# A change to a kernel

A Trainium2 kernel in raw Bass. Each change is traced through the code before it is run; then its result is given, and at the end why.

## The kernel

This version passes the check below. Parts that the changes do not touch are left out, as marked.

~~~python
from contextlib import ExitStack
import concourse.bass as bass
from concourse import mybir
ALU = mybir.AluOpType
ACT = mybir.ActivationFunctionType
F32 = mybir.dt.float32
I32 = mybir.dt.int32
U32 = mybir.dt.uint32
X = mybir.AxisListType.X
P = 128
EPS = 1e-5
NEG = -1e30
PAD = -3e38
STAGES = 9
RING = 3
GROUP = 6
PER_STEP = 3
EXPERTS_PER_STEP = 2
def decoder_layer_program(nc, x, ctx, q_mask, Wq, Wk, Wv, Wo, bo, gamma, beta, Ws, W, w, xb, Wcw, bcw,
                          Wcb, bcb, gate_w, gate_b, w1, b1, w2, b2, wg, bg, w3, b3, out):
    B, L, D = x.shape
    T = ctx.shape[1]
    E, _, FF = w1.shape
    C = L // P
    FC = FF // P
    STEPS = E // EXPERTS_PER_STEP
    FIRST = T - STEPS * PER_STEP * GROUP
    Q4 = 4
    QT = -(-T // Q4)
    QW = P // Q4
    TP = Q4 * QT
    GROUPS = 1 + STEPS * PER_STEP
    assert D == P and L == C * P and 0 < FIRST <= GROUP and T % Q4 == 1 and QT <= QW
    LN = {}
    for kind in [(k, b) for b in range(B) for k in ("in", "attn", "x")] + [("ffn", b) for b in range(B)]:
        LN[kind] = len(LN)
    XB, WX, WCW, WCB = 3 * E * FC, 3 * E * FC + 1, 3 * E * FC + 2, 3 * E * FC + 3
    NROWS = 3 * E * FC + 4
    with ExitStack() as stack:
        def sb(name, shape, dt=F32):
            return stack.enter_context(nc.sbuf_tensor(name, shape, dt))
        def sem(name):
            return stack.enter_context(nc.semaphore(name))
        bank = [stack.enter_context(nc.psum_tensor(f"bank{i}", [P, 512], F32)) for i in range(8)]
        x_sb = sb("x_sb", [P, B * C, D])
        ctx_sb = sb("ctx_sb", [T, B, D])
        mask_i = sb("mask_i", [P, B, T], I32)
        wqkvo = sb("wqkvo", [P, 4, D])
# ... lines 49 to 62 left out
        cols = sb("cols", [P, NROWS])
        ctxT = sb("ctxT", [P, B * T])
        WvT = sb("WvT", [P, P])
        WvWo = sb("WvWo", [P, P])
        txtT = sb("txtT", [P, B * T])
# ... lines 68 to 88 left out
        AT = sb("AT", [P, B, P])
        Cm = sb("Cm", [P, B, P])
        res = sb("res", [P, B, C, D])
        nrm = sb("nrm", [P, B, C, D])
        x1 = sb("x1", [P, B, C, D])
        h1 = sb("h1", [P, B, C, D])
        h1T = sb("h1T", [P, B, L])
        FT = sb("FT", [P, B, L])
        pre = sb("pre", [P, RING, GROUP, L])
        tanh_out = sb("tanh_out", [P, RING, GROUP, L])
        rhoT = sb("rhoT", [P, L])
        rho = sb("rho", [P, C, Q4, QT])
        rmax = sb("rmax", [P, C])
        att = sb("att", [P, 3, C, TP])
        sums = sb("sums", [P, 3, C])
        rden = sb("rden", [P, C])
# ... lines 105 to 125 left out
        attn_w_in, ctx_in, rows_in, ln_rows_in, xw_in, small_in = (
            sem(n) for n in ("attn_w_in", "ctx_in", "rows_in", "ln_rows_in", "xw_in", "small_in"))
        expert_w_in = [sem(f"expert_w_in{h}") for h in range(EXPERTS_PER_STEP)]
        out_stored = sem("out_stored")
        zeroed, ident_ready, consts_ready, rstd_ready, pool_rows = (
# ... lines 131 to 133 left out
        v = {n: sem("v_" + n) for n in (
            "cols", "WvT", "WvWo", "txt", "h0", "neg_kmax", "neg_qmax", "kE", "AT", "C", "h1", "added",
            "exp_in", "wsbs_pre", "h2", "dtop", "we", "weT", "z", "acc", "acc_start")}
        a = {n: sem("a_" + n) for n in (
            "h0T", "kexp", "qexp", "qET", "h1T", "FT", "rhoT", "tanh", "att", "wsbs", "h2T", "etop", "x2b", "silu")}
        t = {n: sem("t_" + n) for n in (
            "cols", "WvWo", "txt", "h0T", "q", "k", "kE", "qET", "AT", "C", "out", "h1T", "FT", "rhoT",
            "rho", "h2T", "gate", "weT", "b3", "x12", "g", "y")}
        block = stack.enter_context(nc.Block())
        def text_group(b, step, j):
            if step is None:
                return b * T, FIRST, 0, GROUPS * b
            return b * T + FIRST + (step * PER_STEP + j) * GROUP, GROUP, (1 + j) % RING, \
                GROUPS * b + 1 + step * PER_STEP + j
        def positive(value):
            return not (isinstance(value, int) and value <= 0)
        attention_banks = [bank[0:4], bank[4:7] + [bank[3]]]
        end_bank = [bank[6], bank[7]]
        def expert_no(b, step, j):
            return E * b + step * EXPERTS_PER_STEP + j
        @block.sync
        def _(sp):
# ... lines 156 to 158 left out
            for i, m in enumerate((Wq, Wk, Wv, Wo)):
                sp.dma_start(wqkvo[:, i, :], m).then_inc(attn_w_in, 16)
            for i, m in enumerate((bo, gamma, beta)):
                sp.dma_start(ln_rows[:, i, :], m.rearrange("(o d) -> o d", o=1).broadcast_to([P, D]))\
# ... lines 163 to 165 left out
            def load_expert(e, h):
# ... lines 167 to 170 left out
                sp.dma_start(w3_sb[:, h, :, :], w3[e].rearrange("(k p) f -> p k f", p=P))\
                    .then_inc(expert_w_in[h], 16)
            for h in range(EXPERTS_PER_STEP):
                load_expert(h, h)
            for b in range(B):
                with sp.Fori(1 if b == 0 else 0, STEPS) as step:
                    for h in range(EXPERTS_PER_STEP):
                        sp.wait_ge(t["y"], expert_no(b, step, h) - 1)
                        load_expert(step * EXPERTS_PER_STEP + h, h)
                sp.wait_ge(v["acc"], E * (b + 1))
                sp.dma_start(out[b].rearrange("(c p) d -> p c d", p=P), acc[:, b, :, :])\
                    .then_inc(out_stored, 16)
            sp.wait_ge(out_stored, 16 * B)
        @block.gpsimd
        def _(pool):
            nc.gpsimd.memset(ident[:], 0.0).then_inc(zeroed, 1)
# ... lines 187 to 216 left out
        def _(act):
# ... lines 218 to 225 left out
            act.dma_start(rows[WCB:WCB + 1, :], Wcb).then_inc(rows_in, 16)
            act.dma_start(ctx_sb[:], ctx.rearrange("b t d -> t b d")).then_inc(ctx_in, 16)
            act.dma_start(mask_i[:], q_mask.rearrange("(o b) t -> o b t", o=1).broadcast_to([P, B, T]))\
                .then_inc(small_in, 16)
            act.dma_start(small[:, 0:E], gate_b.rearrange("(o e) -> o e", o=1).broadcast_to([P, E]))\
                .then_inc(small_in, 16)
            act.dma_start(small[:, E:E + 1], bcw.rearrange("(o e) -> o e", o=1).broadcast_to([P, 1]))\
                .then_inc(small_in, 16)
            act.dma_start(small[:, E + 1:E + 2], bcb.rearrange("(o e) -> o e", o=1).broadcast_to([P, 1]))\
                .then_inc(small_in, 16)
            act.dma_start(gate_sb[:], gate_w).then_inc(small_in, 16)
            act.dma_start(b3_sb[:], b3).then_inc(small_in, 16)
            def attention(b, stage):
                A, Q, K, M = attention_banks[b]
                if stage == 1:
                    act.wait_ge(t["h0T"], b + 1)
                    nc.scalar.copy(h0T[:, b, :], A[:, :]).then_inc(a["h0T"], 1)
                if stage == 2:
                    act.wait_ge(t["k"], b + 1)
                    act.wait_ge(v["neg_kmax"], b + 1)
                    nc.scalar.activation(kET[:, b, :], K[:, :], ACT.Exp, bias=neg_kmax[:, b:b + 1],
                                         accum_out=ksum[:, b:b + 1]).then_inc(a["kexp"], 1)
                    act.wait_ge(v["neg_qmax"], b + 1)
                    for c in range(C):
                        nc.scalar.activation(qE[:, b, c, :], Q[:, c * P:(c + 1) * P], ACT.Exp,
                                             bias=neg_qmax[:, b, c:c + 1],
                                             accum_out=qsum[:, b, c:c + 1]).then_inc(a["qexp"], 1)
                if stage == 3:
                    act.wait_ge(t["qET"], b + 1)
                    nc.scalar.copy(qET[:, b, :], Q[:, :]).then_inc(a["qET"], 1)
                if stage == 8:
                    act.wait_ge(t["h1T"], b + 1)
                    nc.scalar.copy(h1T[:, b, :], M[:, :]).then_inc(a["h1T"], 1)
                    act.wait_ge(t["FT"], b + 1)
                    nc.scalar.activation(FT[:, b, :], A[:, :], ACT.Identity, bias=cols[:, XB:XB + 1])\
                        .then_inc(a["FT"], 1)
            def tanh_group(b, step, j):
                _, n, slot, g = text_group(b, step, j)
                act.wait_ge(v["added"], g + 1)
                used = g if step is None else g - RING + 1
                if not (isinstance(used, int) and used <= 0):
                    act.wait_ge(t["rho"], used)
                nc.scalar.activation(tanh_out[:, slot, 0:n, :], pre[:, slot, 0:n, :], ACT.Tanh)\
                    .then_inc(a["tanh"], 1)
            def cross_end(b, stage):
                if stage == 0:
                    act.wait_ge(t["rho"], GROUPS * (b + 1))
                    nc.scalar.copy(rhoT[:], bank[7][:, :]).then_inc(a["rhoT"], 1)
                if stage == 1:
                    act.wait_ge(v["exp_in"], b + 1)
                    nc.scalar.activation(att[:, 0, :, :], rho[:].rearrange("p c q i -> p c (q i)"),
                                         ACT.Exp).then_inc(a["att"], 1)
                    act.wait_ge(v["wsbs_pre"], b + 1)
                    nc.scalar.activation(wsbs[:, 0, :], wsbs_pre[:, 0, :], ACT.Tanh, bias=small[:, E:E + 1])
                    nc.scalar.activation(wsbs[:, 1, :], wsbs_pre[:, 1, :], ACT.Tanh,
                                         bias=small[:, E + 1:E + 2]).then_inc(a["wsbs"], 1)
                if stage == 3:
                    act.wait_ge(t["h2T"], b + 1)
                    nc.scalar.copy(h2T[:, b, :], end_bank[b][:, :]).then_inc(a["h2T"], 1)
                if stage == 4:
                    act.wait_ge(v["dtop"], b + 1)
                    nc.scalar.activation(etop[:], dtop[:], ACT.Exp).then_inc(a["etop"], 1)
            def gate_half(b, step, h):
                n = expert_no(b, step, h)
                for c in range(FC):
                    act.wait_ge(t["x12"], FC * n + c + 1)
                    if positive(FC * (n - 1) + c + 1):
                        act.wait_ge(v["z"], FC * (n - 1) + c + 1)
                    e = step * EXPERTS_PER_STEP + h
                    nc.scalar.activation(x2b[:, c, :], bank[2 * c + 1][:, :], ACT.Identity,
                                         bias=cols[:, bass.ds(E * FC + FC * e + c, 1)]).then_inc(a["x2b"], 1)
            def silu_half(b, step, h):
                n = expert_no(b, step, h)
                e = step * EXPERTS_PER_STEP + h
                for c in range(FC):
                    act.wait_ge(t["g"], FC * n + c + 1)
                    nc.scalar.activation(s[:, c, :], bank[4 + c][:, :], ACT.Silu,
                                         bias=cols[:, bass.ds(2 * E * FC + FC * e + c, 1)])\
                        .then_inc(a["silu"], 1)
            def experts(b, step, groups=0):
                for h in range(EXPERTS_PER_STEP):
                    gate_half(b, step, h)
                    if groups:
                        tanh_group(b + 1, step + 1, h)
                    silu_half(b, step, h)
                for j in range(EXPERTS_PER_STEP, groups):
                    tanh_group(b + 1, step + 1, j)
            act.wait_ge(v["cols"], 1)
            act.wait_ge(small_in, 16 * 6)
            for stage in range(STAGES):
                attention(0, stage)
            for g in range(GROUPS):
                tanh_group(0, *((g - 1) // PER_STEP, (g - 1) % PER_STEP) if g else (None, 0))
                attention(1, g)
            tanh_group(1, None, 0)
            cross_end(0, 0)
            tanh_group(1, 0, 0)
            cross_end(0, 1)
            tanh_group(1, 0, 1)
            cross_end(0, 3)
            cross_end(0, 4)
            tanh_group(1, 0, 2)
            experts(0, 0, PER_STEP)
            with act.Fori(1, STEPS - 1) as step:
                experts(0, step, PER_STEP)
            gate_half(0, STEPS - 1, 0)
            silu_half(0, STEPS - 1, 0)
            cross_end(1, 0)
            gate_half(0, STEPS - 1, 1)
            cross_end(1, 1)
            silu_half(0, STEPS - 1, 1)
            cross_end(1, 3)
            gate_half(1, 0, 0)
            silu_half(1, 0, 0)
            cross_end(1, 4)
            gate_half(1, 0, 1)
            silu_half(1, 0, 1)
            with act.Fori(1, STEPS) as step:
                experts(1, step)
        @block.tensor
        def _(pe):
            def transposed(out_ap, in_ap, k):
                return nc.tensor.transpose(out_ap, in_ap, ident[0:k, 0:k])
            def attention(b, stage):
                A, Q, K, M = attention_banks[b]
                if stage == 1:
                    pe.wait_ge(v["h0"], b + 1)
                    for c in range(C):
                        mm = transposed(A[:, c * P:(c + 1) * P], h0[:, b, c, :], P)
                    mm.then_inc(t["h0T"], 1)
                    pe.wait_ge(a["h0T"], b + 1)
                    nc.tensor.matmul(K[:, :], wqkvo[:, 1, :], h0T[:, b, :], start=True, stop=True)\
                        .then_inc(t["k"], 1)
                    for c in range(C):
                        mm = nc.tensor.matmul(Q[:, c * P:(c + 1) * P], h0T[:, b, c * P:(c + 1) * P],
                                              wqkvo[:, 0, :], start=True, stop=True)
                    mm.then_inc(t["q"], 1)
                if stage == 3:
                    pe.wait_ge(a["kexp"], b + 1)
                    for c in range(C):
                        mm = transposed(A[:, c * P:(c + 1) * P], kET[:, b, c * P:(c + 1) * P], P)
                    mm.then_inc(t["kE"], 1)
                    pe.wait_ge(a["qexp"], C * (b + 1))
                    for c in range(C):
                        mm = transposed(Q[:, c * P:(c + 1) * P], qE[:, b, c, :], P)
                    mm.then_inc(t["qET"], 1)
                if stage == 4:
                    pe.wait_ge(v["kE"], b + 1)
                    for c in range(C):
                        mm = nc.tensor.matmul(K[:, 0:P], h0[:, b, c, :], kE[:, b, c, :],
                                              start=(c == 0), stop=(c == C - 1))
                    mm.then_inc(t["AT"], 1)
                    pe.wait_ge(v["AT"], b + 1)
                    nc.tensor.matmul(K[:, P:2 * P], AT[:, b, :], WvWo[:], start=True, stop=True)\
                        .then_inc(t["C"], 1)
                if stage == 5:
                    pe.wait_ge(a["qET"], b + 1)
                    pe.wait_ge(v["C"], b + 1)
                    for c in range(C):
                        mm = nc.tensor.matmul(A[:, c * P:(c + 1) * P], qET[:, b, c * P:(c + 1) * P],
                                              Cm[:, b, :], start=True, stop=True)
                    mm.then_inc(t["out"], 1)
                if stage == 8:
                    pe.wait_ge(v["h1"], b + 1)
                    for c in range(C):
                        mm = transposed(M[:, c * P:(c + 1) * P], h1[:, b, c, :], P)
                    mm.then_inc(t["h1T"], 1)
                    pe.wait_ge(a["h1T"], b + 1)
                    nc.tensor.matmul(A[:, :], xw[:, 1, :], h1T[:, b, :], start=True, stop=True)\
                        .then_inc(t["FT"], 1)
            def score_group(b, step, j):
                t0, n, slot, g = text_group(b, step, j)
                pe.wait_ge(a["tanh"], g + 1)
                if b and step is None:
                    pe.wait_ge(a["rhoT"], b)
                for i in range(n):
                    q, row = (t0 - b * T + i) % Q4, (t0 - b * T + i) // Q4
                    mm = nc.tensor.matmul(bank[7][q * QW:(q + 1) * QW, :],
                                          w_pad[:, QW - 1 - row:2 * QW - 1 - row],
                                          tanh_out[:, slot, i, :], start=(row == 0),
                                          stop=(t0 - b * T + i + Q4 >= T))
                mm.then_inc(t["rho"], 1)
            def cross_end(b, stage):
                R = end_bank[b]
                if stage == 0:
                    pe.wait_ge(a["rhoT"], b + 1)
                    for c in range(C):
                        mm = transposed(R[:, c * P:(c + 1) * P], rhoT[:, c * P:(c + 1) * P], P)
                    mm.then_inc(t["rhoT"], 1)
                if stage == 3:
                    pe.wait_ge(v["h2"], b + 1)
                    for c in range(C):
                        mm = transposed(R[:, c * P:(c + 1) * P], h2[:, c, :], P)
                    mm.then_inc(t["h2T"], 1)
                    pe.wait_ge(a["h2T"], b + 1)
                    for c in range(C):
                        mm = nc.tensor.matmul(R[:, c * E:(c + 1) * E], h2T[:, b, c * P:(c + 1) * P],
                                              gate_sb[:], start=True, stop=True)
                    mm.then_inc(t["gate"], 1)
                if stage == 5:
                    pe.wait_ge(v["we"], b + 1)
                    for c in range(C):
                        mm = transposed(R[0:E, c * P:(c + 1) * P], we[:, b, c, :], P)
                    mm.then_inc(t["weT"], 1)
                    pe.wait_ge(v["weT"], b + 1)
                    for c in range(C):
                        mm = nc.tensor.matmul(R[:, c * P:(c + 1) * P], weT[:, c * P:(c + 1) * P],
                                              b3_sb[:], start=True, stop=True)
                    mm.then_inc(t["b3"], 1)
            def expert_up(b, step, h):
                n = expert_no(b, step, h)
                pe.wait_ge(expert_w_in[h], (step + (STEPS * b + 1)) * 64)
                for c in range(FC):
                    if positive(FC * (n - 1) + c + 1):
                        pe.wait_ge(v["z"], FC * (n - 1) + c + 1)
                    nc.tensor.matmul(bank[2 * c][:, :], w1_sb[:, h, c * P:(c + 1) * P], h2T[:, b, :],
                                     start=True, stop=True)
                    nc.tensor.matmul(bank[2 * c + 1][:, :], w2_sb[:, h, c * P:(c + 1) * P], h2T[:, b, :],
                                     start=True, stop=True).then_inc(t["x12"], 1)
            def expert_gate(b, step, h):
                n = expert_no(b, step, h)
                for c in range(FC):
                    if positive(FC * (n - 1) + c + 1):
                        pe.wait_ge(a["silu"], FC * (n - 1) + c + 1)
                    for k in range(FC):
                        if c == 0:
                            pe.wait_ge(v["z"], FC * n + k + 1)
                        mm = nc.tensor.matmul(bank[4 + c][:, :], wg_sb[:, h, k, c * P:(c + 1) * P],
                                              z[:, k, :], start=(k == 0), stop=(k == FC - 1))
                    mm.then_inc(t["g"], 1)
            def expert_down(b, step, h):
                n = expert_no(b, step, h)
                pe.wait_ge(a["silu"], FC * n + FC)
                if positive(n):
                    pe.wait_ge(v["acc"], n)
                for c in range(C):
                    for k in range(FC):
                        mm = nc.tensor.matmul(bank[6][:, c * P:(c + 1) * P], s[:, k, c * P:(c + 1) * P],
                                              w3_sb[:, h, k, :], start=(k == 0), stop=(k == FC - 1))
                mm.then_inc(t["y"], 1)
            pe.wait_ge(ident_ready, 1)
            pe.wait_ge(rows_in, 16 * 7)
            transposed(bank[7][:, 0:NROWS], rows[:], NROWS)
            pe.wait_ge(ctx_in, 16)
            for b in range(B):
                transposed(bank[7][:, NROWS + b * T:NROWS + (b + 1) * T], ctx_sb[:, b, :], T)
            pe.wait_ge(attn_w_in, 64)
            transposed(bank[7][:, 256:384], wqkvo[:, 2, :], P).then_inc(t["cols"], 1)
            pe.wait_ge(v["cols"], 1)
            nc.tensor.matmul(bank[6][:, 0:P], WvT[:], wqkvo[:, 3, :], start=True, stop=True)\
                .then_inc(t["WvWo"], 1)
            pe.wait_ge(xw_in, 32)
            nc.tensor.matmul(bank[7][:, 0:B * T], xw[:, 0, :], ctxT[:], start=True, stop=True)
            for i, col in enumerate((WCW, WCB)):
                mm = nc.tensor.matmul(bank[7][:, (1 + i) * B * T:(2 + i) * B * T],
                                      cols[:, col:col + 1].broadcast_to([P, P]), ctxT[:],
                                      start=True, stop=True)
            mm.then_inc(t["txt"], 1)
            for stage in range(STAGES):
                attention(0, stage)
            pe.wait_ge(v["WvWo"], 1)
            pe.wait_ge(v["txt"], 1)
            for g in range(GROUPS):
                score_group(0, *((g - 1) // PER_STEP, (g - 1) % PER_STEP) if g else (None, 0))
                attention(1, g)
            cross_end(0, 0)
            score_group(1, None, 0)
            cross_end(0, 3)
            score_group(1, 0, 0)
            score_group(1, 0, 1)
            cross_end(0, 5)
            score_group(1, 0, 2)
            pe.wait_ge(v["acc_start"], 1)
            for step in range(STEPS):
                more = step + 1 < STEPS
                expert_up(0, step, 0)
                if more:
                    score_group(1, step + 1, 0)
                if step:
                    expert_down(0, step - 1, 1)
                expert_gate(0, step, 0)
                if not more:
                    cross_end(1, 0)
                expert_up(0, step, 1)
                if more:
                    score_group(1, step + 1, 1)
                expert_down(0, step, 0)
                expert_gate(0, step, 1)
                if more:
                    score_group(1, step + 1, 2)
                else:
                    expert_down(0, step, 1)
                    cross_end(1, 3)
            expert_up(1, 0, 0)
            expert_gate(1, 0, 0)
            expert_up(1, 0, 1)
            cross_end(1, 5)
            expert_down(1, 0, 0)
            expert_gate(1, 0, 1)
            with pe.Fori(1, STEPS) as step:
                expert_up(1, step, 0)
                expert_down(1, step - 1, 1)
                expert_gate(1, step, 0)
                expert_up(1, step, 1)
                expert_down(1, step, 0)
                expert_gate(1, step, 1)
            expert_down(1, STEPS - 1, 1)
        @block.vector
        def _(dve):
            links = 0
            def link(ins):
                nonlocal links
                links += 1
                ins.then_inc(chain, 1)
                dve.wait_ge(chain, links)
            def norm_stats(src):
                for c in range(C):
                    last = nc.vector.bn_stats(stats[:, c, :], src[:, c, :])
                link(last)
                for c in range(C):
                    last = nc.vector.bn_aggr(moments[:, c, :], stats[:, c, :])
                link(last)
                nc.vector.tensor_scalar(var_eps[:], moments[:, :, 1], EPS, None, ALU.add)\
                    .then_inc(var_ready, 1)
            def norm_apply(which, src, dst):
                dve.wait_ge(rstd_ready, LN[which] + 1)
                for c in range(C):
                    last = nc.vector.tensor_scalar(dst[:, c, :], src[:, c, :], moments[:, c, 0:1],
                                                   rstd[:, c:c + 1], ALU.subtract, ALU.mult)
                return last
            def attention(b, stage):
                A, Q, K, M = attention_banks[b]
                xs = x_sb[:, b * C:(b + 1) * C]
                if stage == 0:
                    dve.wait_ge(x_in[b], 16)
                    norm_stats(xs)
                    norm_apply(("in", b), xs, h0[:, b]).then_inc(v["h0"], 1)
                if stage == 2:
                    dve.wait_ge(t["k"], b + 1)
                    nc.vector.tensor_reduce(neg_kmax[:, b:b + 1], K[:, :], X, ALU.max, negate=True)\
                        .then_inc(v["neg_kmax"], 1)
                    dve.wait_ge(t["q"], b + 1)
                    nc.vector.tensor_reduce(neg_qmax[:, b, :], Q[:, :].rearrange("p (c d) -> p c d", c=C),
                                            X, ALU.max, negate=True).then_inc(v["neg_qmax"], 1)
                if stage == 3:
                    dve.wait_ge(t["kE"], b + 1)
                    nc.vector.tensor_copy(kE[:, b].rearrange("p c d -> p (c d)"), A[:, :])\
                        .then_inc(v["kE"], 1)
                if stage == 4:
                    dve.wait_ge(a["kexp"], b + 1)
                    nc.vector.reciprocal(rk[:, b:b + 1], ksum[:, b:b + 1])
                    dve.wait_ge(a["qexp"], C * (b + 1))
                    link(nc.vector.reciprocal(rq[:, b, :], qsum[:, b, :]))
                    dve.wait_ge(t["AT"], b + 1)
                    nc.vector.tensor_copy(AT[:, b, :], K[:, 0:P]).then_inc(v["AT"], 1)
                    dve.wait_ge(t["C"], b + 1)
                    nc.vector.tensor_scalar(Cm[:, b, :], K[:, P:2 * P], rk[:, b:b + 1], float(D) ** -0.5,
                                            ALU.mult, ALU.mult).then_inc(v["C"], 1)
                if stage == 5:
                    dve.wait_ge(t["out"], b + 1)
                    dve.wait_ge(pool_rows, 2 * (b + 1))
                    for c in range(C):
                        last = nc.vector.scalar_tensor_tensor(
                            out=res[:, b, c, :], in0=A[:, c * P:(c + 1) * P], scalar=rq[:, b, c:c + 1],
                            in1=h0bo[:, b, c, :], op0=ALU.mult, op1=ALU.add)
                    link(last)
                    norm_stats(res[:, b])
                if stage == 6:
                    link(norm_apply(("attn", b), res[:, b], nrm[:, b]))
                    link(nc.vector.tensor_tensor(nrm[:, b], nrm[:, b],
                                                 ln_rows[:, 1:2, :].broadcast_to([P, C, D]), ALU.mult))
                    link(nc.vector.tensor_tensor(x1[:, b], nrm[:, b], xbeta[:, b], ALU.add))
                if stage == 7:
                    norm_stats(x1[:, b])
                if stage == 8:
                    norm_apply(("x", b), x1[:, b], h1[:, b]).then_inc(v["h1"], 1)
            def add_group(b, step, j):
                t0, n, slot, g = text_group(b, step, j)
                used = g if step is None else g - RING + 1
                if not (isinstance(used, int) and used <= 0):
                    dve.wait_ge(a["tanh"], used)
                for i in range(n):
                    last = nc.vector.tensor_scalar(pre[:, slot, i, :], FT[:, b, :],
                                                   txtT[:, bass.ds(t0 + i, 1)], None, ALU.add)
                last.then_inc(v["added"], 1)
            def cross_end(b, stage):
                R = end_bank[b]
                if stage == 0:
                    dve.wait_ge(t["rhoT"], b + 1)
                    if b > 0:
                        dve.wait_ge(a["att"], b)
                    link(nc.vector.tensor_tensor(
                        rho[:], R[:, :].rearrange("p (c q i) -> p c q i", c=C, q=Q4)[:, :, :, 0:QT],
                        mask_f[:, b].unsqueeze(1).broadcast_to([P, C, Q4, QT]), ALU.add))
                    r = rho[:].rearrange("p c q i -> p c (q i)")
                    link(nc.vector.tensor_reduce(rmax[:], r, X, ALU.max))
                    nc.vector.tensor_tensor(r, r, rmax[:].unsqueeze(2).broadcast_to([P, C, TP]),
# ... lines 623 to 648 left out
                if stage == 4:
# ... lines 650 to 671 left out
                    link(last)
                    nc.vector.tensor_tensor(we[:, b], we[:, b], we1[:], ALU.add).then_inc(v["we"], 1)
                if stage == 5:
                    dve.wait_ge(t["weT"], b + 1)
                    nc.vector.tensor_copy(weT[:], R[0:E, :]).then_inc(v["weT"], 1)
                    dve.wait_ge(t["b3"], b + 1)
                    nc.vector.tensor_tensor(acc[:, b], R[:, :].rearrange("p (c d) -> p c d", c=C), x2[:],
                                            ALU.add).then_inc(v["acc_start"], 1)
                    dve.wait_ge(v["acc_start"], b + 1)
            def glu(b, step, h):
                n = expert_no(b, step, h)
                e = step * EXPERTS_PER_STEP + h
                for c in range(FC):
                    dve.wait_ge(a["x2b"], FC * n + c + 1)
                    nc.vector.scalar_tensor_tensor(out=z[:, c, :], in0=bank[2 * c][:, :],
                                                   scalar=cols[:, bass.ds(FC * e + c, 1)],
                                                   in1=x2b[:, c, :], op0=ALU.add, op1=ALU.mult)\
                        .then_inc(v["z"], 1)
            def accumulate(b, step, h):
                n = expert_no(b, step, h)
                e = step * EXPERTS_PER_STEP + h
                dve.wait_ge(t["y"], n + 1)
                if positive(n):
                    dve.wait_ge(v["acc"], n)
                for c in range(C):
                    last = nc.vector.scalar_tensor_tensor(out=acc[:, b, c, :],
                                                          in0=bank[6][:, c * P:(c + 1) * P],
                                                          scalar=we[:, b, c, bass.ds(e, 1)],
                                                          in1=acc[:, b, c, :], op0=ALU.mult, op1=ALU.add)
                last.then_inc(v["acc"], 1)
            attention(0, 0)
            dve.wait_ge(t["cols"], 1)
            nc.vector.tensor_copy(cols[:], bank[7][:, 0:NROWS])
            nc.vector.tensor_copy(ctxT[:], bank[7][:, NROWS:NROWS + B * T])
            nc.vector.tensor_copy(WvT[:], bank[7][:, 256:384]).then_inc(v["cols"], 1)
            nc.vector.memset(w_pad[:], 0.0)
            nc.vector.memset(cwcb[:], 0.0)
            link(nc.vector.memset(mask_f[:], PAD))
            dve.wait_ge(t["WvWo"], 1)
            nc.vector.tensor_copy(WvWo[:], bank[6][:, 0:P]).then_inc(v["WvWo"], 1)
            for stage in range(1, STAGES):
                attention(0, stage)
                if stage == 2:
                    dve.wait_ge(v["cols"], 1)
                    nc.vector.tensor_copy(w_pad[:, QW - 1:QW], cols[:, WX:WX + 1])
                    dve.wait_ge(small_in, 16 * 6)
                    dve.wait_ge(t["txt"], 1)
                    nc.vector.tensor_copy(txtT[:], bank[7][:, 0:B * T])
                    full = (QT - 1) * Q4
                    for b in range(B):
                        for i in range(2):
                            at = (1 + i) * B * T + b * T
                            nc.vector.tensor_copy(
                                cwcb[:, i, b, :, 0:QT - 1],
                                bank[7][:, at:at + full].rearrange("p (i q) -> p q i", q=Q4))
                            nc.vector.tensor_copy(cwcb[:, i, b, 0, QT - 1:QT],
                                                  bank[7][:, at + full:at + T])
                        nc.vector.tensor_scalar(
                            mask_f[:, b, :, 0:QT - 1],
                            mask_i[:, b, 0:full].rearrange("p (i q) -> p q i", q=Q4),
                            -1.0, 1.0, ALU.mult, ALU.add)
                        last = nc.vector.tensor_scalar(mask_f[:, b, 0, QT - 1:QT], mask_i[:, b, full:T],
                                                       -1.0, 1.0, ALU.mult, ALU.add)
                    link(last)
                    for b in range(B):
                        nc.vector.tensor_scalar(mask_f[:, b, :, 0:QT - 1], mask_f[:, b, :, 0:QT - 1],
                                                NEG, None, ALU.mult)
                        nc.vector.tensor_scalar(mask_f[:, b, 0, QT - 1:QT], mask_f[:, b, 0, QT - 1:QT],
                                                NEG, None, ALU.mult)
                    dve.wait_ge(consts_ready, 2)
                    nc.vector.tensor_copy(expert_id[:], expert_i[:]).then_inc(v["txt"], 1)
                    dve.wait_ge(v["txt"], 1)
            dve.wait_ge(a["FT"], 1)
            for g in range(GROUPS):
                add_group(0, *((g - 1) // PER_STEP, (g - 1) % PER_STEP) if g else (None, 0))
                attention(1, g)
            dve.wait_ge(a["FT"], 2)
            add_group(1, None, 0)
            add_group(1, 0, 0)
            cross_end(0, 0)
            cross_end(0, 1)
            add_group(1, 0, 1)
            cross_end(0, 2)
            cross_end(0, 3)
            cross_end(0, 4)
            cross_end(0, 5)
            add_group(1, 0, 2)
            def experts(step):
                glu(0, step, 0)
                add_group(1, step + 1, 0)
                if positive(step):
                    accumulate(0, step - 1, 1)
                glu(0, step, 1)
                add_group(1, step + 1, 1)
                accumulate(0, step, 0)
                add_group(1, step + 1, 2)
            experts(0)
            with dve.Fori(1, STEPS - 1) as step:
                experts(step)
            glu(0, STEPS - 1, 0)
            accumulate(0, STEPS - 2, 1)
            cross_end(1, 0)
            glu(0, STEPS - 1, 1)
            cross_end(1, 1)
            cross_end(1, 2)
            accumulate(0, STEPS - 1, 0)
            cross_end(1, 3)
            accumulate(0, STEPS - 1, 1)
            glu(1, 0, 0)
            cross_end(1, 4)
            glu(1, 0, 1)
            cross_end(1, 5)
            accumulate(1, 0, 0)
            with dve.Fori(1, STEPS) as step:
                glu(1, step, 0)
                accumulate(1, step - 1, 1)
                glu(1, step, 1)
                accumulate(1, step, 0)
            accumulate(1, STEPS - 1, 1)
_INS = ["x", "ctx_1024", "mask_BxS2_ik0", "L0_attn_Wq", "L0_attn_Wk", "L0_attn_Wv", "L0_attn_Wo",
        "L0_attn_bo", "L0_attn_gamma", "L0_attn_beta", "L0_xattn_Ws", "L0_xattn_W", "L0_xattn_w",
# ... lines 793 to 795 left out
def kernel(**inputs):
    import numpy as _np
    import concourse.bacc as _bacc
    from concourse import mybir as _mybir
# ... lines 800 to 802 left out
    for name in _INS:
        a = _np.ascontiguousarray(inputs[name])
        arrays[f"in_{name}_dram"] = a
        args.append(nc.dram_tensor(f"in_{name}_dram", a.shape, _mybir.dt.from_np(a.dtype),
                                   kind="ExternalInput").ap())
    out = nc.dram_tensor("out_dram", inputs["x"].shape, _mybir.dt.float32, kind="ExternalOutput").ap()
# ... lines 809 to 812 left out
~~~

## The check

Each version is built for the chip and then run in the instruction-level simulator with its race detector on. The run must end, and the outputs must be finite and agree with the reference within bounds. A version can fail by a data race, a semaphore race, a deadlock, NaN or inf, wrong values, a read of memory that it has not written, or a refusal by the build. The simulator fills memory that was never written with NaN and refuses most reads of bytes that still belong to an earlier tile.

## Change 1, to the kernel above

~~~diff
--- before.py
+++ after.py
@@ -13,8 +13,7 @@
 PAD = -3e38
 STAGES = 9
 RING = 3
-GROUP = 6
-PER_STEP = 3
+GROUP = 8
 EXPERTS_PER_STEP = 2
 def decoder_layer_program(nc, x, ctx, q_mask, Wq, Wk, Wv, Wo, bo, gamma, beta, Ws, W, w, xb, Wcw, bcw,
                           Wcb, bcb, gate_w, gate_b, w1, b1, w2, b2, wg, bg, w3, b3, out):
@@ -24,12 +23,12 @@
     C = L // P
     FC = FF // P
     STEPS = E // EXPERTS_PER_STEP
-    FIRST = T - STEPS * PER_STEP * GROUP
+    GROUPS = -(-T // GROUP)
+    FIRST = T - (GROUPS - 1) * GROUP
     Q4 = 4
     QT = -(-T // Q4)
     QW = P // Q4
     TP = Q4 * QT
-    GROUPS = 1 + STEPS * PER_STEP
     assert D == P and L == C * P and 0 < FIRST <= GROUP and T % Q4 == 1 and QT <= QW
     LN = {}
     for kind in [(k, b) for b in range(B) for k in ("in", "attn", "x")] + [("ffn", b) for b in range(B)]:
@@ -94,8 +93,7 @@
         h1 = sb("h1", [P, B, C, D])
         h1T = sb("h1T", [P, B, L])
         FT = sb("FT", [P, B, L])
-        pre = sb("pre", [P, RING, GROUP, L])
-        tanh_out = sb("tanh_out", [P, RING, GROUP, L])
+        ring = sb("ring", [P, RING, GROUP, L])
         rhoT = sb("rhoT", [P, L])
         rho = sb("rho", [P, C, Q4, QT])
         rmax = sb("rmax", [P, C])
@@ -140,11 +138,16 @@
             "cols", "WvWo", "txt", "h0T", "q", "k", "kE", "qET", "AT", "C", "out", "h1T", "FT", "rhoT",
             "rho", "h2T", "gate", "weT", "b3", "x12", "g", "y")}
         block = stack.enter_context(nc.Block())
-        def text_group(b, step, j):
-            if step is None:
-                return b * T, FIRST, 0, GROUPS * b
-            return b * T + FIRST + (step * PER_STEP + j) * GROUP, GROUP, (1 + j) % RING, \
-                GROUPS * b + 1 + step * PER_STEP + j
+        def text_group(g):
+            b, k = divmod(g, GROUPS)
+            return b, FIRST + (k - 1) * GROUP if k else 0, GROUP if k else FIRST, g % RING
+        def spread(first):
+            groups = list(range(first, B * GROUPS))
+            return [groups[2 * e:2 * e + 1] for e in range(E)], [groups[2 * e + 1:2 * e + 2] for e in range(E)]
+        add_after_glu, add_after_acc = spread(GROUPS + 3)
+        tanh_before_silu, tanh_after_silu = spread(GROUPS + 2)
+        score_after_up, score_after_gate = spread(GROUPS + 1)
+        end_stages = [([], [])] * (E - 3) + [([0], [1]), ([2], [3]), ([4], [5])]
         def positive(value):
             return not (isinstance(value, int) and value <= 0)
         attention_banks = [bank[0:4], bank[4:7] + [bank[3]]]
@@ -259,13 +262,10 @@
                     act.wait_ge(t["FT"], b + 1)
                     nc.scalar.activation(FT[:, b, :], A[:, :], ACT.Identity, bias=cols[:, XB:XB + 1])\
                         .then_inc(a["FT"], 1)
-            def tanh_group(b, step, j):
-                _, n, slot, g = text_group(b, step, j)
+            def tanh_group(g):
+                _, _, n, slot = text_group(g)
                 act.wait_ge(v["added"], g + 1)
-                used = g if step is None else g - RING + 1
-                if not (isinstance(used, int) and used <= 0):
-                    act.wait_ge(t["rho"], used)
-                nc.scalar.activation(tanh_out[:, slot, 0:n, :], pre[:, slot, 0:n, :], ACT.Tanh)\
+                nc.scalar.activation(ring[:, slot, 0:n, :], ring[:, slot, 0:n, :], ACT.Tanh)\
                     .then_inc(a["tanh"], 1)
             def cross_end(b, stage):
                 if stage == 0:
@@ -302,46 +302,35 @@
                     nc.scalar.activation(s[:, c, :], bank[4 + c][:, :], ACT.Silu,
                                          bias=cols[:, bass.ds(2 * E * FC + FC * e + c, 1)])\
                         .then_inc(a["silu"], 1)
-            def experts(b, step, groups=0):
-                for h in range(EXPERTS_PER_STEP):
-                    gate_half(b, step, h)
-                    if groups:
-                        tanh_group(b + 1, step + 1, h)
-                    silu_half(b, step, h)
-                for j in range(EXPERTS_PER_STEP, groups):
-                    tanh_group(b + 1, step + 1, j)
             act.wait_ge(v["cols"], 1)
             act.wait_ge(small_in, 16 * 6)
             for stage in range(STAGES):
                 attention(0, stage)
             for g in range(GROUPS):
-                tanh_group(0, *((g - 1) // PER_STEP, (g - 1) % PER_STEP) if g else (None, 0))
+                tanh_group(g)
                 attention(1, g)
-            tanh_group(1, None, 0)
             cross_end(0, 0)
-            tanh_group(1, 0, 0)
+            tanh_group(GROUPS)
             cross_end(0, 1)
-            tanh_group(1, 0, 1)
+            tanh_group(GROUPS + 1)
             cross_end(0, 3)
             cross_end(0, 4)
-            tanh_group(1, 0, 2)
-            experts(0, 0, PER_STEP)
-            with act.Fori(1, STEPS - 1) as step:
-                experts(0, step, PER_STEP)
-            gate_half(0, STEPS - 1, 0)
-            silu_half(0, STEPS - 1, 0)
-            cross_end(1, 0)
-            gate_half(0, STEPS - 1, 1)
-            cross_end(1, 1)
-            silu_half(0, STEPS - 1, 1)
-            cross_end(1, 3)
-            gate_half(1, 0, 0)
-            silu_half(1, 0, 0)
-            cross_end(1, 4)
-            gate_half(1, 0, 1)
-            silu_half(1, 0, 1)
-            with act.Fori(1, STEPS) as step:
-                experts(1, step)
+            for e in range(E):
+                step, h = divmod(e, EXPERTS_PER_STEP)
+                gate_half(0, step, h)
+                for g in tanh_before_silu[e]:
+                    tanh_group(g)
+                for stage in end_stages[e][0]:
+                    cross_end(1, stage)
+                silu_half(0, step, h)
+                for g in tanh_after_silu[e]:
+                    tanh_group(g)
+                for stage in end_stages[e][1]:
+                    cross_end(1, stage)
+            with act.Fori(0, STEPS) as step:
+                for h in range(EXPERTS_PER_STEP):
+                    gate_half(1, step, h)
+                    silu_half(1, step, h)
         @block.tensor
         def _(pe):
             def transposed(out_ap, in_ap, k):
@@ -393,17 +382,17 @@
                     pe.wait_ge(a["h1T"], b + 1)
                     nc.tensor.matmul(A[:, :], xw[:, 1, :], h1T[:, b, :], start=True, stop=True)\
                         .then_inc(t["FT"], 1)
-            def score_group(b, step, j):
-                t0, n, slot, g = text_group(b, step, j)
+            def score_group(g):
+                b, t0, n, slot = text_group(g)
                 pe.wait_ge(a["tanh"], g + 1)
-                if b and step is None:
+                if b and t0 == 0:
                     pe.wait_ge(a["rhoT"], b)
                 for i in range(n):
-                    q, row = (t0 - b * T + i) % Q4, (t0 - b * T + i) // Q4
+                    q, row = (t0 + i) % Q4, (t0 + i) // Q4
                     mm = nc.tensor.matmul(bank[7][q * QW:(q + 1) * QW, :],
                                           w_pad[:, QW - 1 - row:2 * QW - 1 - row],
-                                          tanh_out[:, slot, i, :], start=(row == 0),
-                                          stop=(t0 - b * T + i + Q4 >= T))
+                                          ring[:, slot, i, :], start=(row == 0),
+                                          stop=(t0 + i + Q4 >= T))
                 mm.then_inc(t["rho"], 1)
             def cross_end(b, stage):
                 R = end_bank[b]
@@ -464,16 +453,22 @@
                                               w3_sb[:, h, k, :], start=(k == 0), stop=(k == FC - 1))
                 mm.then_inc(t["y"], 1)
             pe.wait_ge(ident_ready, 1)
+            pe.wait_ge(attn_w_in, 64)
+            attention(0, 1)
+            transposed(bank[7][:, 256:384], wqkvo[:, 2, :], P)
             pe.wait_ge(rows_in, 16 * 7)
             transposed(bank[7][:, 0:NROWS], rows[:], NROWS)
             pe.wait_ge(ctx_in, 16)
             for b in range(B):
-                transposed(bank[7][:, NROWS + b * T:NROWS + (b + 1) * T], ctx_sb[:, b, :], T)
-            pe.wait_ge(attn_w_in, 64)
-            transposed(bank[7][:, 256:384], wqkvo[:, 2, :], P).then_inc(t["cols"], 1)
+                mm = transposed(bank[7][:, NROWS + b * T:NROWS + (b + 1) * T], ctx_sb[:, b, :], T)
+            mm.then_inc(t["cols"], 1)
+            attention(0, 3)
             pe.wait_ge(v["cols"], 1)
             nc.tensor.matmul(bank[6][:, 0:P], WvT[:], wqkvo[:, 3, :], start=True, stop=True)\
                 .then_inc(t["WvWo"], 1)
+            pe.wait_ge(v["WvWo"], 1)
+            attention(0, 4)
+            attention(0, 5)
             pe.wait_ge(xw_in, 32)
             nc.tensor.matmul(bank[7][:, 0:B * T], xw[:, 0, :], ctxT[:], start=True, stop=True)
             for i, col in enumerate((WCW, WCB)):
@@ -481,45 +476,36 @@
                                       cols[:, col:col + 1].broadcast_to([P, P]), ctxT[:],
                                       start=True, stop=True)
             mm.then_inc(t["txt"], 1)
-            for stage in range(STAGES):
-                attention(0, stage)
-            pe.wait_ge(v["WvWo"], 1)
+            attention(0, 8)
             pe.wait_ge(v["txt"], 1)
+            attention(1, 1)
             for g in range(GROUPS):
-                score_group(0, *((g - 1) // PER_STEP, (g - 1) % PER_STEP) if g else (None, 0))
-                attention(1, g)
+                score_group(g)
+                if g > 1:
+                    attention(1, g)
             cross_end(0, 0)
-            score_group(1, None, 0)
             cross_end(0, 3)
-            score_group(1, 0, 0)
-            score_group(1, 0, 1)
+            score_group(GROUPS)
             cross_end(0, 5)
-            score_group(1, 0, 2)
             pe.wait_ge(v["acc_start"], 1)
-            for step in range(STEPS):
-                more = step + 1 < STEPS
-                expert_up(0, step, 0)
-                if more:
-                    score_group(1, step + 1, 0)
-                if step:
-                    expert_down(0, step - 1, 1)
-                expert_gate(0, step, 0)
-                if not more:
-                    cross_end(1, 0)
-                expert_up(0, step, 1)
-                if more:
-                    score_group(1, step + 1, 1)
-                expert_down(0, step, 0)
-                expert_gate(0, step, 1)
-                if more:
-                    score_group(1, step + 1, 2)
-                else:
-                    expert_down(0, step, 1)
-                    cross_end(1, 3)
+            for e in range(E):
+                step, h = divmod(e, EXPERTS_PER_STEP)
+                expert_up(0, step, h)
+                for g in score_after_up[e]:
+                    score_group(g)
+                if e:
+                    expert_down(0, *divmod(e - 1, EXPERTS_PER_STEP))
+                for stage in end_stages[e][0]:
+                    cross_end(1, stage)
+                expert_gate(0, step, h)
+                for g in score_after_gate[e]:
+                    score_group(g)
+                for stage in end_stages[e][1]:
+                    cross_end(1, stage)
             expert_up(1, 0, 0)
+            expert_down(0, STEPS - 1, 1)
             expert_gate(1, 0, 0)
             expert_up(1, 0, 1)
-            cross_end(1, 5)
             expert_down(1, 0, 0)
             expert_gate(1, 0, 1)
             with pe.Fori(1, STEPS) as step:
@@ -599,14 +585,13 @@
                     norm_stats(x1[:, b])
                 if stage == 8:
                     norm_apply(("x", b), x1[:, b], h1[:, b]).then_inc(v["h1"], 1)
-            def add_group(b, step, j):
-                t0, n, slot, g = text_group(b, step, j)
-                used = g if step is None else g - RING + 1
-                if not (isinstance(used, int) and used <= 0):
-                    dve.wait_ge(a["tanh"], used)
+            def add_group(g):
+                b, t0, n, slot = text_group(g)
+                if g >= RING:
+                    dve.wait_ge(t["rho"], g - RING + 1)
                 for i in range(n):
-                    last = nc.vector.tensor_scalar(pre[:, slot, i, :], FT[:, b, :],
-                                                   txtT[:, bass.ds(t0 + i, 1)], None, ALU.add)
+                    last = nc.vector.tensor_scalar(ring[:, slot, i, :], FT[:, b, :],
+                                                   txtT[:, b * T + t0 + i:b * T + t0 + i + 1], None, ALU.add)
                 last.then_inc(v["added"], 1)
             def cross_end(b, stage):
                 R = end_bank[b]
@@ -700,18 +685,20 @@
                                                           in1=acc[:, b, c, :], op0=ALU.mult, op1=ALU.add)
                 last.then_inc(v["acc"], 1)
             attention(0, 0)
-            dve.wait_ge(t["cols"], 1)
-            nc.vector.tensor_copy(cols[:], bank[7][:, 0:NROWS])
-            nc.vector.tensor_copy(ctxT[:], bank[7][:, NROWS:NROWS + B * T])
-            nc.vector.tensor_copy(WvT[:], bank[7][:, 256:384]).then_inc(v["cols"], 1)
             nc.vector.memset(w_pad[:], 0.0)
             nc.vector.memset(cwcb[:], 0.0)
             link(nc.vector.memset(mask_f[:], PAD))
-            dve.wait_ge(t["WvWo"], 1)
-            nc.vector.tensor_copy(WvWo[:], bank[6][:, 0:P]).then_inc(v["WvWo"], 1)
             for stage in range(1, STAGES):
                 attention(0, stage)
                 if stage == 2:
+                    dve.wait_ge(t["cols"], 1)
+                    nc.vector.tensor_copy(cols[:], bank[7][:, 0:NROWS])
+                    nc.vector.tensor_copy(ctxT[:], bank[7][:, NROWS:NROWS + B * T])
+                    nc.vector.tensor_copy(WvT[:], bank[7][:, 256:384]).then_inc(v["cols"], 1)
+                if stage == 3:
+                    dve.wait_ge(t["WvWo"], 1)
+                    nc.vector.tensor_copy(WvWo[:], bank[6][:, 0:P]).then_inc(v["WvWo"], 1)
+                if stage == 5:
                     dve.wait_ge(v["cols"], 1)
                     nc.vector.tensor_copy(w_pad[:, QW - 1:QW], cols[:, WX:WX + 1])
                     dve.wait_ge(small_in, 16 * 6)
@@ -741,46 +728,36 @@
                     dve.wait_ge(consts_ready, 2)
                     nc.vector.tensor_copy(expert_id[:], expert_i[:]).then_inc(v["txt"], 1)
                     dve.wait_ge(v["txt"], 1)
+            attention(1, 0)
             dve.wait_ge(a["FT"], 1)
             for g in range(GROUPS):
-                add_group(0, *((g - 1) // PER_STEP, (g - 1) % PER_STEP) if g else (None, 0))
-                attention(1, g)
+                add_group(g)
+                if g > 0:
+                    attention(1, g)
             dve.wait_ge(a["FT"], 2)
-            add_group(1, None, 0)
-            add_group(1, 0, 0)
-            cross_end(0, 0)
-            cross_end(0, 1)
-            add_group(1, 0, 1)
-            cross_end(0, 2)
-            cross_end(0, 3)
+            add_group(GROUPS)
+            add_group(GROUPS + 1)
+            for stage in range(4):
+                cross_end(0, stage)
+            add_group(GROUPS + 2)
             cross_end(0, 4)
             cross_end(0, 5)
-            add_group(1, 0, 2)
-            def experts(step):
-                glu(0, step, 0)
-                add_group(1, step + 1, 0)
-                if positive(step):
-                    accumulate(0, step - 1, 1)
-                glu(0, step, 1)
-                add_group(1, step + 1, 1)
-                accumulate(0, step, 0)
-                add_group(1, step + 1, 2)
-            experts(0)
-            with dve.Fori(1, STEPS - 1) as step:
-                experts(step)
-            glu(0, STEPS - 1, 0)
-            accumulate(0, STEPS - 2, 1)
-            cross_end(1, 0)
-            glu(0, STEPS - 1, 1)
-            cross_end(1, 1)
-            cross_end(1, 2)
-            accumulate(0, STEPS - 1, 0)
-            cross_end(1, 3)
+            for e in range(E):
+                step, h = divmod(e, EXPERTS_PER_STEP)
+                glu(0, step, h)
+                for g in add_after_glu[e]:
+                    add_group(g)
+                for stage in end_stages[e][0]:
+                    cross_end(1, stage)
+                if e:
+                    accumulate(0, *divmod(e - 1, EXPERTS_PER_STEP))
+                for g in add_after_acc[e]:
+                    add_group(g)
+                for stage in end_stages[e][1]:
+                    cross_end(1, stage)
+            glu(1, 0, 0)
             accumulate(0, STEPS - 1, 1)
-            glu(1, 0, 0)
-            cross_end(1, 4)
             glu(1, 0, 1)
-            cross_end(1, 5)
             accumulate(1, 0, 0)
             with dve.Fori(1, STEPS) as step:
                 glu(1, step, 0)
~~~

### Trace

1. Hunks in order.
   - Constants: `GROUP = 8`, `PER_STEP` goes.
   - Shapes: `GROUPS` and `FIRST` now come from `T`.
   - SBUF: `pre` and `tanh_out` are replaced by one `ring`.
   - `text_group(g)`, `spread` and `end_stages` are the new schedule tables.
   - ACT: `tanh_group` works in place on `ring` and no longer waits on `t["rho"]`; the expert loop for b=0 is unrolled.
   - PE: `score_group` reads `ring`. In the prologue, `attention(0, 1)` moves in front of the transposes into bank 7, and stages 3, 4, 5 and 8 are interleaved. `attention(1, 1)` moves forward, and the experts are unrolled.
   - DVE: `add_group` waits on `t["rho"]`. The copies of `cols`, `ctxT` and `WvT` move into stage 2, `WvWo` into stage 3, and the text constants into stage 5. `attention(1, 0)` moves forward, and the experts are unrolled.

2. Sizes. A bank has 512 fp32 and `h1T` of length L fills `M[:, :]`, so L=512 and C=4. Banks `2*c+1` and `4+c`, with bank 6 for the down product, fit FC=2. T and E are not printed as numbers. E=8 and T=77 satisfy the old asserts: the old FIRST is 77-72=5, and 77%4=1. These values serve as a worked example. The new GROUPS is 10, FIRST = 77-72 = 5, and B*GROUPS = 20.

3. Space. The old pair took 2*3*6*512*4 = 73,728 bytes per partition. The new `ring` takes 3*8*512*4 = 49,152. The total shrinks.

4. Do the schedule tables cover every group once?
   - Adds: 10, 11 and 12 are explicit, then 13..19 over e=0..3.
   - Tanh: 10 and 11 are explicit, then 12..19 over e=0..3.
   - Scores: 10 is explicit, then 11..19 over e=0..4.
   - `end_stages` gives stages 0 to 5 at e=5, 6, 7, after the last score at e=4. Coverage is complete.

5. Is the shared ring safe? Group g uses slot g%3. Group 3 reuses slot 0, and DVE first waits `t["rho"]` at 3-3+1 = 1, which group 0's scores raise. Group 19 uses slot 1 and waits 17, which is group 16's score. Tanh of group g waits `v["added"]` at g+1, and the score waits `a["tanh"]` at g+1. The in-place activation reads and writes the same elements with the same pattern. The removed tanh wait on `rho` is implied by the add's wait, because tanh follows the add. The ring closes.

6. PE prologue, the first moved lines:
   `pe.wait_ge(attn_w_in, 64)`, then `attention(0, 1)`. That stage waits `v["h0"]` at 1, transposes h0 into bank 0, raises `t["h0T"]`, and then executes `pe.wait_ge(a["h0T"], b + 1)`, which is 1. Only afterwards come the transposes into bank 7, ending in `mm.then_inc(t["cols"], 1)`. Question: can ACT raise `a["h0T"]` before `t["cols"]` exists?

7. ACT order. After its DMA issues, the printed unchanged lines are `act.wait_ge(v["cols"], 1)`, `act.wait_ge(small_in, 16 * 6)`, and then `for stage in range(STAGES): attention(0, stage)`. The increment `nc.scalar.copy(h0T[:, b, :], A[:, :]).then_inc(a["h0T"], 1)` lies in stage 1 of that loop. So ACT cannot raise `a["h0T"]` until `v["cols"]` is 1.

8. DVE order. `attention(0, 0)` raises `v["h0"]` to 1. The memsets and their link follow. Stage 1 has no DVE body. Stage 2 starts with `dve.wait_ge(t["k"], b + 1)`, and only after that stage come `dve.wait_ge(t["cols"], 1)` and the copies ending in `.then_inc(v["cols"], 1)`. Before the change these copies stood right after `attention(0, 0)`, with PE's `t["cols"]` issued ahead of any stage.

9. Values by hand. `v["h0"]`=1 and `t["h0T"]`=1. `a["h0T"]`=0, so PE holds. `v["cols"]`=0, so ACT holds. `t["k"]`=0, so DVE holds, since `t["k"]` is raised by the K matmul behind PE's held wait. `t["cols"]`=0 is also behind that wait. Even if DVE skipped `t["k"]`, it would still need `t["cols"]`. The cycle is PE on `a["h0T"]`, ACT on `v["cols"]`, and DVE on `t["k"]` and `t["cols"]`, back to PE.

10. Could another writer break the cycle? The only printed increment of `v["cols"]` is the WvT copy, and the only one of `a["h0T"]` is the scalar copy in stage 1. The ACT lines left out before the DMAs, and the Pool lines that involve `rstd_of`, are not visible and carry no changed text. On the printed lines nothing releases any of the three waits. Engines have separate streams and meet only through semaphores, as the Trainium skill's architecture overview states, so no other schedule helps.

11. Is there a race before the stop? PE has written bank 0 only, behind `v["h0"]`. DVE has written its normalisation buffers, `w_pad`, `cwcb` and `mask_f`, and nobody has read the last three. ACT has touched no compute buffer in its printed body. Bank 7 and bank 6 are untouched. Nothing unordered shows.

12. The remaining places, briefly. `attention(1, 1)` writes bank 6 after `pe.wait_ge(v["WvWo"], 1)`, so the DVE read there is finished. The scores start on bank 7 behind `v["txt"]`, after DVE's reads of the text products. LN order stays in0, attn0, x0, in1, which matches `LN`. The operands of `ring` and the static `txtT` column are legal shapes (a `[P, 1]` scalar). No build refusal is apparent.

13. Weighing. The circular wait of steps 6 to 9 is met in the first stage of the prologue on every schedule, before any ring or bank hazard could matter. Forecast: the run stops with PE, ACT and DVE all waiting, a deadlock.

Verdict before the run: it deadlocks (chance of passing: 3 in 100).

### Result

The version deadlocked.

~~~text
DeadlockException: Deadlock detected!
simulate(): machine quiescent with 58 timeline(s) still parked — deadlock:
  core 0 I-1178: parked on SemWait { wait: SyncWait { sync_type: semaphore, id: 158, ant_name: Some("t_k"), wait_mode: sem_ge_imm, wait_value: Some(1), wait_reg: None }, receive_overhead_ns: 7 }
  core 0 I-173: parked on SemWait { wait: SyncWait { sync_type: semaphore, id: 117, ant_name: Some("var_ready"), wait_mode: sem_ge_imm, wait_value: Some(2), wait_reg: None }, receive_overhead_ns: 35 }
[cut]
~~~

## Trying a fix

Steps 6 to 9 found this cycle: I-1178 on `t_k` >= 1 fits DVE's stage 2 wait. I-173 on `var_ready` >= 2 likely awaits DVE's second normalisation; the message is cut. ACT needs `cols` only in stage 8. A second cycle is also mended: SP reloads after `v["acc"]` 8, behind `expert_up(1, 0, 0)`.

~~~diff
--- before.py
+++ after.py
@@ -260,4 +260,5 @@
                     act.wait_ge(t["h1T"], b + 1)
                     nc.scalar.copy(h1T[:, b, :], M[:, :]).then_inc(a["h1T"], 1)
+                    act.wait_ge(v["cols"], 1)
                     act.wait_ge(t["FT"], b + 1)
                     nc.scalar.activation(FT[:, b, :], A[:, :], ACT.Identity, bias=cols[:, XB:XB + 1])\
@@ -303,5 +304,4 @@
                                          bias=cols[:, bass.ds(2 * E * FC + FC * e + c, 1)])\
                         .then_inc(a["silu"], 1)
-            act.wait_ge(v["cols"], 1)
             act.wait_ge(small_in, 16 * 6)
             for stage in range(STAGES):
@@ -503,6 +503,6 @@
                 for stage in end_stages[e][1]:
                     cross_end(1, stage)
+            expert_down(0, STEPS - 1, 1)
             expert_up(1, 0, 0)
-            expert_down(0, STEPS - 1, 1)
             expert_gate(1, 0, 0)
             expert_up(1, 0, 1)
@@ -756,6 +756,6 @@
                 for stage in end_stages[e][1]:
                     cross_end(1, stage)
+            accumulate(0, STEPS - 1, 1)
             glu(1, 0, 0)
-            accumulate(0, STEPS - 1, 1)
             glu(1, 0, 1)
             accumulate(1, 0, 0)
~~~

ACT can now copy `h0T` and run stages 2 and 3 without `cols`; the wait still guards the bias in stage 8. At the batch change, the last down product and accumulation of b=0 come before anything that needs b=1 weights, so SP's wait for `v["acc"]` is met. Sizes and counts stay. The remaining risk is the order of left-out Pool lines and a hazard of the moved prologue; the printed ring and bank orders close. Chance of passing: 86 in 100.

The patched version passed the check.

The patched version passes, so the run bears out the cure of the prologue; it was not run on a chip. No run tested the swap hunks alone. "ACT needs `cols` only in stage 8" is false: `gate_half` and `silu_half` read it too, later. The swaps give up issuing `expert_up(1, 0, 0)` and its `glu` ahead of the last b=0 product and accumulation; moving SP's wait for `v["acc"]` and its store of b=0 behind all of SP's loads would, by the printed code, break the second cycle too. The `var_ready` reading guesses at a left-out line.

## Why change 1 failed

The deciding rule comes from the code: a circular wait never ends. Before the change, PE issued the transposes that raise `t["cols"]` ahead of any attention stage, and DVE made its copies before stage 2, so ACT's early gate could open.

The second cycle, read from the code, follows the same rule: SP loads the weights of b=1 only after the last accumulation of b=0, so no expert product of b=1 may be queued ahead of what that accumulation needs. The old order issued the last `expert_down` of b=0 first.

The Trainium skill's page on debugging hangs lists unsatisfiable semaphore waits as a cause of hangs, so a chip would hang too.

The trace in hindsight. The forecast of the trace was right, and steps 6 to 9 decided it. Step 1 is false where it lets the change unroll the experts on PE: PE's b=0 loop was already the Python loop `for step in range(STEPS)`, and its `pe.Fori(1, STEPS)` for b=1 stays. Step 12 passed over the expert hand-over "briefly" and so missed the second cycle, SP on `v["acc"]` against PE on `expert_w_in[0]`; the patched version does not have it. Step 10 leaned on left-out ACT and Pool lines carrying no hidden increment, and the deadlock bears that out. The failing run stopped before the ring, which step 5 closed; the patched version keeps it and passes.

To carry over. When work is reordered on one engine's queue, follow each wait inside the moved block to the other engine and check every wait standing ahead of the matching increment there, including unchanged gates such as `v["cols"]`. Do the same where expert work of one batch is moved across the SP's store and load order.
